# A change to a kernel

A Trainium2 kernel in raw Bass. Each change is traced through the code before it is run; then its result is given, and at the end why.

## The inputs

From the reference program:

~~~python
kernel_name = 'mk_xattn_ffn_d1_seqx_r8_0ba293'
~~~

The reference program's inputs, by name, type and shape:

~~~text
x: float32 [32, 64, 512]
ctx_4096: float32 [32, 64, 512]
L0_xattn_Wq: float32 [64, 64]
L0_xattn_bq: float32 [64]
L0_xattn_Wk: float32 [64, 64]
L0_xattn_bk: float32 [64]
L0_xattn_Wv: float32 [64, 64]
L0_xattn_bv: float32 [64]
L0_xattn_Wo: float32 [64, 64]
L0_xattn_bo: float32 [64]
L0_ffn_gate_w: int32 [512, 1792]
L0_ffn_gate_z: int32 [4, 1792]
L0_ffn_gate_s: float32 [4, 1792]
L0_ffn_up_w: int32 [512, 1792]
L0_ffn_up_z: int32 [4, 1792]
L0_ffn_up_s: float32 [4, 1792]
L0_ffn_down_w: int32 [1792, 512]
L0_ffn_down_z: int32 [14, 512]
L0_ffn_down_s: float32 [14, 512]
~~~

## The kernel

This version passes the check below. Parts that the changes do not touch are left out, as marked.

~~~python
from contextlib import ExitStack
import concourse.bass as bass
from concourse import mybir
F32 = mybir.dt.float32
F32R = mybir.dt.float32r
I32 = mybir.dt.int32
ALU = mybir.AluOpType
ACT = mybir.ActivationFunctionType
AX_X = mybir.AxisListType.X
P = 128
EPS = 1e-5
def xattn_ffn(nc, x, ctx, Wq, bq, Wk, bk, Wv, bv, Wo, bo,
              gate_w, gate_z, gate_s, up_w, up_z, up_s, down_w, down_z, down_s, out):
    B, D, L = x.shape
    Lh = 64
    NC = L // P
    NT = B * D // P
    I = gate_w.shape[1]
    NG = L // P
    NI = I // P
    CT = 4
    NCH = NT // CT
# ... lines 23 to 26 left out
    PRE = CT
# ... lines 28 to 65 left out
    before = {k: p for p, k in zip([("A", PRE - 1)] + burst_seq, burst_seq)}
    ring = [("X", t) for t in range(PRE)]
    for q in range(PLACES):
        if down_at(q):
            n, b = down_at(q)
            ring.append(("D", n, b))
# ... lines 72 to 77 left out
    ring.append(("YB", NC - 1))
    slot = {u: i for i, u in enumerate(ring)}
    wide = slot["D", *down_at(PER * (NCH - 1))]
    wide += (2 - wide) % 4
    pieces = []
    for i in range(NI // 2):
        pieces += [("gu", 0, i), ("gu", 1, i)]
        if i >= 1:
            pieces.append(("d", 0, i - 1))
    pieces.append(("d", 0, NI // 2 - 1))
# ... lines 88 to 93 stand in the diff
    def by_vector(k):
        return k >= EARLY and k % 2 == 0
    def zeros_at(k):
        return k % 4 if k < 8 else 2 + k % 2
    zeros_so_far = [sum(zeros_at(i) == zeros_at(k) for i in range(k + 1)) for k in range(NP)]
# ... lines 99 to 103 left out
    with ExitStack() as keep:
        def sem(name):
            return keep.enter_context(nc.semaphore(name))
        def sb(name, shape, dt=F32, stack=keep):
            return stack.enter_context(nc.sbuf_tensor(name, shape, dt))
        x_sb = sb("x_sb", [P, NT, L])
        xT = sb("xT", [P, 2, 2, NG, CR], F32R)
        with ExitStack() as s1:
            wgu_in = sb("wgu_in", [P, 2, NG, I], I32, s1)
            wd_in = sb("wd_in", [P, NI, L], I32, s1)
        wgu = sb("wgu", [P, 2, NG, I], F32R)
        wd = sb("wd", [P, NI, L], F32R)
        with ExitStack() as s2:
            z_in = sb("z_in", [P, 4, 2 * CR], I32, s2)
        yT0 = sb("yT0", [P, NC, CR])
        yT1 = sb("yT1", [P, NC, CR])
# ... lines 120 to 123 left out
        with ExitStack() as s4:
            sg = sb("sg", [P, 2, NG, NI], F32, s4)
# ... lines 126 to 134 left out
        wraw = xn2[0:D, 0, 0:4 * D].rearrange("o (m i) -> o m i", m=4)
        s_raw = xn2[:, 1, 0:2 * P].rearrange("r (a p) -> r a p", a=2)
        b_row = xn2[0:1, 1, 2 * P:2 * P + 4 * D].rearrange("a (m o) -> a m o", m=4)
        ones = xn2[0:1, 0, 2 * P:3 * P]
        qkT = sb("qkT", [P, 2, 2 * NC * D])
        v_sb = sb("v_sb", [P, 2, 2, 4 * Lh])
        e_sb = sb("e_sb", [P, 2, 2, NC, D])
        aT = sb("aT", [P, 2, 4 * D])
        ident = sb("ident", [P, P])
        wT = sb("wT", [P, 4, D])
        warm = sb("warm", [P, 1])
        bqk = sb("bqk", [P, 2, D])
        bvo = sb("bvo", [P, 2])
        ratio = sb("ratio", [P, 2, NG - 1, NI])
        half_g = sb("half_g", [P, NI])
        last_u = sb("last_u", [P, NI])
        sd = sb("sd", [P, NI, NC])
        st6 = sb("st6", [P, 2, 6])
        mv = sb("mv", [P, 2, NT, 2])
        ve = sb("ve", [P, 2, NT])
        rs = sb("rs", [P, 2, NT])
        nm = sb("nm", [P, 2, NT])
        power = sb("power", [P, 1])
        mx = sb("mx", [P, 2 * NC])
        sm = sb("sm", [P, 2 * NC])
        ri = sb("ri", [P, 2 * NC])
        banks = keep.enter_context(nc.psum_tensor("banks", [P, 8, 512], F32))
        G_BANK, U_BANK, RING_BANK = (0, 2), (1, 3), 4
        s_wsm, s_wsm2, s_bias, s_bvo, s_sc, s_id, s_warm = (
            sem(n) for n in ("s_wsm", "s_wsm2", "s_bias", "s_bvo", "s_sc", "s_id", "s_warm"))
        s_x = [sem(f"s_xin{t}") for t in range(NT)]
        s_ctxp = [sem(f"s_ctxp{t}") for t in range(PRE)]
        s_ctx = [sem(f"s_ctx{i}") for i in range(2)]
# ... lines 168 to 175 stand in the diff
        s_rs = [sem(f"s_rs{m}") for m in range(2)]
        s_nm = [sem(f"s_nm{m}") for m in range(2)]
        s_xn, s_xnp, s_xn2, s_xn2p, s_pr = (sem(n) for n in ("s_xn", "s_xnp", "s_xn2", "s_xn2p", "s_pr"))
        s_bQK, s_bS, s_bV, s_bM, s_bA = (sem(n) for n in ("s_bQK", "s_bS", "s_bV", "s_bM", "s_bA"))
        s_qk, s_mx, s_sub, s_exp, s_sum, s_ri, s_p = (
            sem(n) for n in ("s_qk", "s_mx", "s_sub", "s_exp", "s_sum", "s_ri", "s_p"))
        s_v, s_aT, s_x1 = sem("s_v"), sem("s_aT"), sem("s_x1")
        s_full, s_free, s_xhi = sem("s_full"), sem("s_free"), sem("s_xhi")
        s_G = [sem(f"s_G{i}") for i in range(2)]
        s_U = [sem(f"s_U{i}") for i in range(2)]
        s_Gs = [sem(f"s_Gs{i}") for i in range(2)]
        s_Us = [sem(f"s_Us{i}") for i in range(2)]
        s_tanh, s_gt, s_uf, s_h, s_hi, s_lo = (
            sem(n) for n in ("s_tanh", "s_gt", "s_uf", "s_h", "s_hi", "s_lo"))
        s_lastn, s_lastX, s_lasthi, s_lastlo = (sem(n) for n in ("s_lastn", "s_lastX", "s_lasthi", "s_lastlo"))
        s_out = sem("s_out")
# ... lines 192 to 196 left out
        def wait_ctx(eng, t):
            if t < PRE:
                eng.wait_ge(s_ctxp[t], 16)
            else:
# ... lines 201 to 207 stand in the diff
        def unit_bank(u):
            if slot[u] < PRE:
                return RING_BANK
# ... lines 211 to 219 left out
        def piece_z(k):
            zt = z_in[:, zeros_at(k), :]
            return zt.rearrange("p (g n) -> p g n", g=NG if pieces[k][0] == "gu" else 2)
# ... lines 223 to 229 left out
        def flat(a):
            return a[:, :, :, :].rearrange("p m g t -> p (m g t)")
        block = keep.enter_context(nc.Block())
        @block.sync
        def _(sync):
            def load_x(t):
                sync.dma_start(x_sb[:, t, :], xf[:, t, :]).then_inc(s_x[t], 16)
            def load_ctx(t):
                if t < PRE:
                    sync.dma_start(ctx_pre[:, t, :], cf[:, t, :]).then_inc(s_ctxp[t], 16)
                    return
                if t >= PRE + 2:
                    sync.wait_ge(s_bV, t - 1)
                sync.dma_start(ctx_sb[:, t % 2, :], cf[:, t, :]).then_inc(s_ctx[t % 2], 16)
# ... lines 244 to 250 left out
            def load_zeros(k):
                where, m, i = pieces[k]
                last = zeros_last(k)
                if last is not None and by_vector(last):
                    sync.wait_ge(s_deqv, 2 * ready(last)[0])
                elif last is not None:
                    sync.wait_ge(s_dif, ready(last)[1])
                if where == "gu":
                    z = (gate_z, up_z)[m][:, 2 * i * P:(2 * i + 2) * P]
                else:
# ... lines 261 to 288 stand in the diff
                load_zeros(k)
                if 4 <= k < 4 + NT - PRE - 2:
                    load_x(PRE - 2 + k)
            for c in range(1, NCH):
                for t in range(CT * c + 6, min(CT * c + 10, NT)):
                    load_ctx(t)
                for t in range(CT * (c - 1), CT * c):
                    sync.wait_ge(s_free, slot["Y", t] + 1)
                    sync.dma_start(of[:, t, :], x_sb[:, t, :]).then_inc(s_out, 16)
            for b in range(NC):
                sync.wait_ge(s_free, slot["YB", b] + 1)
                cols = slice(b * P, (b + 1) * P)
                sync.dma_start(of[:, NT - CT:, cols], x_sb[:, NT - CT:, cols]).then_inc(s_out, 16)
            sync.wait_ge(s_out, 16 * NT)
        @block.gpsimd
        def _(pool):
            pool.memset(ident[:, :], 0.0).then_inc(s_id, 1)
            pool.wait_ge(s_id, 1)
            pool.affine_select(out=ident[:, :], in_=ident[:, :], compare_op=ALU.not_equal, fill=1.0,
# ... lines 308 to 313 left out
            def rstd(m, t):
                pool.wait_ge(s_ve[m], t + 1)
                pool.tensor_tensor(rs[:, m, t:t + 1], ve[:, m, t:t + 1], power[:, :], ALU.pow).then_inc(s_rs[m], 1)
            def weigh(t):
                pool.wait_ge(s_ri, t + 1)
                e = e_sb[:, t % 2, :, :, :].rearrange("p h c e -> p (h c) e")
                pool.tensor_tensor(e, e, ri[:, :].unsqueeze(2).to_broadcast([P, 2 * NC, D]), ALU.mult).then_inc(s_p, 1)
            def norm1(t):
                pool.wait_ge(s_nm[0], t + 1)
                pool.wait_ge(s_bQK, t - 1)
                pool.tensor_scalar(xn[:, t % 2, :], x_sb[:, t, :], rs[:, 0, t:t + 1], nm[:, 0, t:t + 1],
                                   ALU.mult, ALU.add).then_inc(s_xnp, 1)
            def norm2(t):
                pool.wait_ge(s_nm[1], t + 1)
                pool.wait_ge(s_full, slot["X", t - 2] + 1)
                pool.tensor_scalar(xn2[:, t % 2, :], x_sb[:, t, :], rs[:, 1, t:t + 1], nm[:, 1, t:t + 1],
                                   ALU.mult, ALU.add).then_inc(s_xn2p, 1)
            def less_zeros(k):
                pool.wait_ge(s_w[k], 16)
                wait_zeros(pool, k)
                pool.tensor_tensor(piece_of(wgu_in, wd_in, k), piece_of(wgu_in, wd_in, k), piece_z(k),
                                   ALU.subtract).then_inc(s_dif, 1)
# ... lines 336 to 340 left out
            def high(n):
                pool.wait_ge(s_h, n + 1)
                if n >= 2:
                    pool.wait_ge(s_full, slot["D", n - 2, NC - 1] + 1)
# ... lines 345 to 351 left out
            def raised():
                pool.wait_ge(s_pr, 3)
                pool.tensor_copy(sp_[:, :, :, :], fl[:, :, :].unsqueeze(2).to_broadcast([P, 2, NG, NI])).then_inc(s_low, 1)
            def ratios():
                pool.wait_ge(s_pr, 6)
                pool.tensor_tensor(ratio[:, :, :, :], sp_[:, :, 0:NG - 1, :], ab[:, :, 1:NG, :], ALU.mult).then_inc(s_low, 1)
# ... lines 358 to 380 stand in the diff
                    rstd(0, norm1_at[1][q])
                if q in norm2_at[1]:
                    rstd(1, norm2_at[1][q])
                if q in norm2_at[3]:
                    norm2(norm2_at[3][q])
                if q in norm1_at[3]:
                    norm1(norm1_at[3][q])
                if q - 4 in sv_after:
                    weigh(sv_after[q - 4])
                if at and at[1] == NG - 1:
# ... lines 391 to 394 left out
                if q in piece_after and not by_vector(piece_after[q]):
                    less_zeros(piece_after[q])
        @block.scalar
        def _(act):
            def load(s, dst, src):
                act.dma_start(dst, src).then_inc(s, 16)
# ... lines 401 to 407 stand in the diff
            load(s_wsm2, wraw[:, 3, :], Wo)
            def normalise(dst, m, t):
                act.wait_ge(s_nm[m], t + 1)
                return act.activation(dst, x_sb[:, t, :], ACT.Identity, bias=nm[:, m, t:t + 1],
                                      scale=rs[:, m, t:t + 1])
            def norm1(t):
                if t >= 2:
                    act.wait_ge(s_bQK, t - 1)
# ... lines 416 to 422 stand in the diff
            def take_v(t):
                act.wait_ge(s_bV, t + 1)
                if t >= PRE:
                    act.wait_ge(s_bS, t + 1)
                if t >= 2:
                    act.wait_ge(s_bA, t - 1)
                act.activation(v_sb[:, t % 2, :, :], banks[:, 6:8, 256:512], ACT.Identity,
                               bias=bvo[:, 0:1]).then_inc(s_v, 1)
            def power_of(t):
                act.wait_ge(s_sub, t + 1)
                act.activation(e_sb[:, t % 2, :, :, :], e_sb[:, t % 2, :, :, :], ACT.Exp, scale=SCALE).then_inc(s_exp, 1)
            def take_a(t):
                act.wait_ge(s_bM, t + 1)
                if t >= 1:
                    act.wait_ge(s_bA, t)
                if t >= PRE:
                    act.wait_ge(s_x1, t)
                act.copy(aT[:, :, :], banks[:, 6:8, 0:256]).then_inc(s_aT, 1)
            def take_x(t):
                act.wait_ge(s_full, slot["X", t] + 1)
                c = t // CT
                if c >= 2:
                    act.wait_ge(s_U[1], 2 * NI * (c - 1))
                cols = slice(t % CT * P, (t % CT + 1) * P)
                act.copy(xT[:, c % 2, 0, :, cols], blocks(unit_bank(("X", t)))).then_inc(s_xhi, 1)
            def convert(k):
                act.wait_ge(s_dif, ready(k)[1])
                act.copy(piece_of(wgu, wd, k), piece_of(wgu_in, wd_in, k)).then_inc(s_deqa, 1)
            def rescale(n, g):
                it = n % NI
                for bank, full, done, m in ((G_BANK[n % 2], s_G, s_Gs, 0), (U_BANK[n % 2], s_U, s_Us, 1)):
                    act.wait_ge(full[n % 2], NG * (n // 2) + g + 1)
                    act.activation(banks[:, bank, :], banks[:, bank, :], ACT.Copy,
                                   scale=ratio[:, m, g, it:it + 1]).then_inc(done[n % 2], 1)
            def gate(n):
                it = n % NI
                act.wait_ge(s_G[n % 2], NG * (n // 2 + 1))
                if n >= 2:
                    act.wait_ge(s_lo, n - 1)
                act.activation(t_sb[:, n % 2, :], banks[:, G_BANK[n % 2], :], ACT.Tanh,
                               scale=half_g[:, it:it + 1]).then_inc(s_tanh, 1)
            def take_u(n):
                it = n % NI
                act.wait_ge(s_U[n % 2], NG * (n // 2 + 1))
                if n >= 1:
                    act.wait_ge(s_h, n)
                act.activation(u_sb[:, :], banks[:, U_BANK[n % 2], :], ACT.Copy,
                               scale=last_u[:, it:it + 1]).then_inc(s_uf, 1)
            def high(n):
                act.wait_ge(s_h, n + 1)
                act.wait_ge(s_full, slot["D", n - 2, NC - 1] + 1)
# ... lines 474 to 502 stand in the diff
            for h, done in enumerate((s_lastn, s_xn2)):
                cols = slice(2 * h * P, (2 * h + 2) * P)
                act.activation(xn2[:, t % 2, cols], x_sb[:, t, cols], ACT.Identity, bias=nm[:, 1, t:t + 1],
                               scale=rs[:, 1, t:t + 1]).then_inc(done, 1)
            for h, done in enumerate((s_lasthi, s_xhi)):
                act.wait_ge((s_lastX, s_full)[h], (1, PRE)[h])
                g = slice(2 * h, 2 * h + 2)
                act.copy(xT[:, 0, 0, g, t * P:(t + 1) * P], blocks(RING_BANK + h)[:, g, :]).then_inc(done, 1)
            convert(PRE - 1)
            act.wait_ge(s_prep, 1)
            for q in range(PLACES):
                at = step_at(q)
                if at and at[1] < NG - 1:
# ... lines 516 to 521 left out
                if q in sv_after:
                    take_v(sv_after[q])
                if q - 3 in sv_after:
                    power_of(sv_after[q - 3])
                if q - 1 in mix_after:
                    take_a(mix_after[q - 1])
                if q in x_after:
                    take_x(x_after[q])
                if q - 4 in piece_after and not by_vector(piece_after[q - 4]):
                    convert(piece_after[q - 4])
        @block.tensor
        def _(pe):
            HALVES = [slice(i * D, (i + 1) * D) for i in range(2)]
            TURNS = [(0, 0), (0, 1), (1, 0), (1, 1)]
            def project(t):
# ... lines 537 to 542 left out
                for m, src in enumerate((xn[:, t % 2, :], ctx_of(t))):
                    for c in range(NC):
                        for b, hp in TURNS:
                            r, k = HALVES[b], HALVES[hp]
                            h = 2 * c + hp
                            mm = pe.matmul(banks[k, at + b, (m * NC + c) * D:(m * NC + c + 1) * D],
                                           src[r, h * Lh:(h + 1) * Lh], wT[r, m, :], start=True, stop=True)
                mm.then_inc(s_bQK, 1)
            def score(t):
                at = pair("S", t)
                pe.wait_ge(s_qk, 2 * (t + 1))
                for c in range(NC):
                    for hp, b in TURNS:
                        r, o = HALVES[hp], HALVES[b]
                        mm = pe.matmul(banks[o, at + hp, c * D:(c + 1) * D], qkT[r, b, c * D:(c + 1) * D],
                                       qkT[r, b, (NC + c) * D:(NC + c + 1) * D], start=True, stop=True)
                mm.then_inc(s_bS, 1)
            def values(t):
                wait_ctx(pe, t)
                for b, g in TURNS:
                    r, o = HALVES[b], HALVES[g]
                    mm = pe.matmul(banks[o, 6 + b, 256:512], wT[r, 2, :], ctx_of(t)[r, g * 256:(g + 1) * 256],
                                   start=True, stop=True)
                mm.then_inc(s_bV, 1)
            def mix(t):
                pe.wait_ge(s_p, t + 1)
                for j in range(NC):
                    for b, g in TURNS:
                        r, o = HALVES[b], HALVES[g]
                        h = NC * g + j
                        mm = pe.matmul(banks[o, 6 + b, j * D:(j + 1) * D], e_sb[r, t % 2, h % 2, h // 2, :], wT[r, 3, :],
                                       start=True, stop=True)
                mm.then_inc(s_bM, 1)
            def apply(t):
                at = pair("A", t)
                pe.wait_ge(s_aT, t + 1)
                pe.wait_ge(s_v, t + 1)
                for j in range(NC):
                    for g, b in TURNS:
                        r, o = HALVES[g], HALVES[b]
                        mm = pe.matmul(banks[o, at + g, 256 + j * Lh:256 + (j + 1) * Lh],
                                       aT[r, b, j * D:(j + 1) * D], v_sb[r, t % 2, b, j * Lh:(j + 1) * Lh],
                                       start=True, stop=True)
                mm.then_inc(s_bA, 1)
            def free_slot(u):
                if freed_for(u) > 0:
                    pe.wait_ge(s_free, freed_for(u))
                if slot[u] == wide:
                    pe.wait_ge(s_x1, NT)
                return banks[:, unit_bank(u), :]
            def turn_x(t):
                bank = free_slot(("X", t))
                if t < PRE:
                    pe.wait_ge(s_xn2, t + 1)
                else:
                    pe.wait_ge(s_xn2p, t - PRE + 1)
                for g in range(NG):
                    mm = pe.transpose(bank[:, g * P:(g + 1) * P], xn2[:, t % 2, g * P:(g + 1) * P], ident[:, :])
                mm.then_inc(s_full, 1)
            def turn_y(t):
                c, i = divmod(t, CT)
                bank = free_slot(("Y", t))
                pe.wait_ge(s_free, slot["D", NI * (c + 1) - 1, NC - 1] + 1)
                for b in range(NC):
                    mm = pe.transpose(bank[:, b * P:(b + 1) * P], yT[c % 2][:, b, i * P:(i + 1) * P], ident[:, :])
                mm.then_inc(s_full, 1)
            def turn_last(b):
                bank = free_slot(("YB", b))
                pe.wait_ge(s_free, slot["D", NS - 1, b] + 1)
                for i in range(CT):
                    mm = pe.transpose(bank[:, i * P:(i + 1) * P], yT[(NCH - 1) % 2][:, b, i * P:(i + 1) * P],
                                      ident[:, :])
                mm.then_inc(s_full, 1)
            def gate_up(n, g):
                c, it = divmod(n, NI)
                if g == 0:
                    if n == 0:
                        pe.wait_ge(s_free, PRE - 1)
                        pe.wait_ge(s_lastlo, 1)
                    elif it == 0:
# ... lines 623 to 632 stand in the diff
                                                  (U_BANK[n % 2], s_U, s_Us, s_uf, 1)):
                    if g:
                        pe.wait_ge(done[n % 2], (NG - 1) * (n // 2) + g)
# ... lines 636 to 638 left out
                    pe.matmul(banks[:, bank, :], w, xT[:, c % 2, 0, g, :], start=g == 0, stop=False,
                              skip_group_check=True)
                    pe.matmul(banks[:, bank, :], w, xT[:, c % 2, 1, g, :], start=False, stop=True,
                              skip_group_check=True).then_inc(full[n % 2], 1)
            def down(n, b):
                it = n % NI
                bank = free_slot(("D", n, b))
                if b == 0:
                    pe.wait_ge(s_lo, n + 1)
                    if n < NI and n % 2 == 0:
# ... lines 649 to 652 left out
            def wait_burst(kind, t):
                if kind == "QK":
                    pe.wait_ge(s_qk, 2 * (t + 1))
                elif kind == "SV":
                    pe.wait_ge(s_sub, t + 1)
                    pe.wait_ge(s_v, t + 1)
                elif kind == "A":
                    pe.wait_ge(s_x1, t + 1)
                else:
                    pe.wait_ge(s_aT, t + 1)
            def stir(n, bank=RING_BANK + 1):
                while n > 0:
                    k = min(n, NC)
                    pe.matmul(blocks(bank)[:, 0:k, :], ident[:, :], ident[:, :].unsqueeze(1).to_broadcast([P, k, P]),
# ... lines 667 to 673 stand in the diff
                    mm = pe.matmul(banks[r, 4, m * D:(m + 1) * D], wraw[:, m, :], ident[0:D, 0:D], start=True, stop=True)
            mm.then_inc(s_tr, 1)
            pe.wait_ge(s_id, 4)
            pe.wait_ge(s_bias, 32)
            pe.matmul(banks[:, 7, 0:2 * D], ones, b_row[:, 0:2, :], start=True, stop=True).then_inc(s_brow, 1)
# ... lines 679 to 685 stand in the diff
            for m in range(2, 4):
                for r in HALVES:
                    mm = pe.matmul(banks[r, 7, m * D:(m + 1) * D], wraw[:, m, :], ident[0:D, 0:D], start=True, stop=True)
            pe.wait_ge(s_bvo, 32)
            for m in range(2):
# ... lines 691 to 726 stand in the diff
                for g in range(2 * h, 2 * h + 2):
# ... lines 728 to 734 stand in the diff
                if down_at(q):
                    n, b = down_at(q)
                    down(n, b)
                    if n == NS - 1 and b >= 1:
                        turn_last(b - 1)
                if q in x_after:
                    turn_x(x_after[q])
                if q in y_after:
                    turn_y(y_after[q])
                if q in burst_after:
                    kind, t = burst_after[q]
                    wait_burst(*before[kind, t])
                    if kind == "QK":
                        project(t)
                    elif kind == "SV":
                        values(t)
                        score(t)
                    elif kind == "A":
                        apply(t)
                    else:
                        if kind == "MA":
                            apply(t - 1)
                        mix(t)
            turn_last(NC - 1)
        @block.vector
        def _(dve):
            def stats(m, t):
                if m == 0:
                    dve.wait_ge(s_x[t], 16)
                else:
                    dve.wait_ge(s_x1, t + 1)
                dve.bn_stats(st6[:, m, :], x_sb[:, t, :]).then_inc(s_st[m], 1)
                dve.wait_ge(s_st[m], t + 1)
                dve.bn_aggr(mv[:, m, t, :], st6[:, m, :]).then_inc(s_ag[m], 1)
                dve.wait_ge(s_ag[m], t + 1)
                dve.tensor_scalar(ve[:, m, t:t + 1], mv[:, m, t, 1:2], EPS, None, ALU.add).then_inc(s_ve[m], 1)
            def shift(m, t):
                dve.wait_ge(s_rs[m], t + 1)
                dve.tensor_scalar(nm[:, m, t:t + 1], mv[:, m, t, 0:1], rs[:, m, t:t + 1], -1.0,
                                  ALU.mult, ALU.mult).then_inc(s_nm[m], 1)
            def take_qk(t, b):
                at = pair("QK", t)
                dve.wait_ge(s_bQK, t + 1)
                if t >= 1:
                    dve.wait_ge(s_bS, t)
                q = qkT[:, b, :].rearrange("p (m c o) -> p m c o", m=2, c=NC)
                s = banks[:, at + b, :].rearrange("p (m c o) -> p m c o", m=2, c=NC)
                dve.tensor_tensor(q, s, bqk[:, :, :].unsqueeze(2).to_broadcast([P, 2, NC, D]), ALU.add).then_inc(s_qk, 1)
            def scores(t):
                at = pair("S", t)
                return banks[:, at:at + 2, 0:256].rearrange("p h (c e) -> p h c e", e=D)
            def heads(a):
                return a[:, :].rearrange("p (h c) -> p h c", h=2)
            def most(t):
                dve.wait_ge(s_bS, t + 1)
                if t >= PRE:
                    dve.wait_ge(s_v, t + 1)
                dve.tensor_reduce(heads(mx), scores(t), AX_X, ALU.max).then_inc(s_mx, 1)
            def less_max(t):
                dve.wait_ge(s_mx, t + 1)
                if t >= 2:
                    dve.wait_ge(s_bM, t - 1)
                dve.tensor_tensor(e_sb[:, t % 2, :, :, :], scores(t), heads(mx).unsqueeze(3).to_broadcast([P, 2, NC, D]),
# ... lines 798 to 803 stand in the diff
                dve.reciprocal(ri[:, :], sm[:, :]).then_inc(s_ri, 1)
            def residual(t):
                at = pair("A", t)
                dve.wait_ge(s_bA, t + 1)
                if t >= PRE and t % CT < CT - 1:
                    dve.wait_ge(s_bM, t + 2)
                x = x_sb[:, t, :].rearrange("p (g l) -> p g l", g=2)
                dve.scalar_tensor_tensor(x, banks[:, at:at + 2, 256:512], bvo[:, 1:2], x,
                                         ALU.add, ALU.add).then_inc(s_x1, 1)
            def rest_x(t):
                dve.wait_ge(s_xhi, t + 1)
                c = t // CT
                cols = slice(t % CT * P, (t % CT + 1) * P)
                dve.tensor_tensor(xT[:, c % 2, 1, :, cols], blocks(unit_bank(("X", t))),
                                  xT[:, c % 2, 0, :, cols].bitcast(F32), ALU.subtract).then_inc(s_free, 1)
            def less_zeros(k, half):
                dve.wait_ge(s_w[k], 16)
                wait_zeros(dve, k)
                n = (NG if pieces[k][0] == "gu" else 2) // 2
                g = slice(half * n, (half + 1) * n)
                dve.tensor_tensor(piece_of(wgu, wd, k)[:, g, :], piece_of(wgu_in, wd_in, k)[:, g, :],
                                  piece_z(k)[:, g, :], ALU.subtract).then_inc(s_deqv, 1)
            def prepare():
                dve.wait_ge(s_scl, 2)
                dve.scalar_tensor_tensor(flat(ab), flat(sg), -1.0, flat(sg), ALU.mult, ALU.max).then_inc(s_pr, 1)
                dve.wait_ge(s_pr, 1)
                dve.tensor_reduce(fl[:, :, :], ab[:, :, :, :].rearrange("p m g t -> p m t g"),
                                  AX_X, ALU.max).then_inc(s_pr, 1)
                dve.wait_ge(s_pr, 2)
                dve.tensor_scalar(fl[:, :, :], fl[:, :, :], 2.0 ** -30, 1e-37, ALU.mult, ALU.max).then_inc(s_pr, 1)
# ... lines 834 to 843 stand in the diff
                t = t_sb[:, n % 2, :]
                dve.wait_ge(s_tanh, n + 1)
                dve.scalar_tensor_tensor(t, t, 1.0, banks[:, G_BANK[n % 2], :], ALU.add, ALU.mult).then_inc(s_gt, 1)
            def take_down(n, b):
                c, it = divmod(n, NI)
                u = ("D", n, b)
                y = yT[c % 2][:, b, :]
                bank = banks[:, unit_bank(u), :]
                dve.wait_ge(s_full, slot[u] + 1)
                if it == 0:
                    if c <= 1 and b == 0:
                        wait_weights(dve, NP - 1 if c else 5)
                    dve.tensor_scalar(y, bank, sd[:, it, b:b + 1], None, ALU.mult).then_inc(s_free, 1)
                    return
                dve.wait_ge(s_free, slot["D", n - 1, b] + 1)
                dve.scalar_tensor_tensor(y, bank, sd[:, it, b:b + 1], y, ALU.mult, ALU.add).then_inc(s_free, 1)
            def add_y(t):
                dve.wait_ge(s_full, slot["Y", t] + 1)
                dve.tensor_tensor(x_sb[:, t, :], banks[:, unit_bank(("Y", t)), :], x_sb[:, t, :],
                                  ALU.add).then_inc(s_free, 1)
            def add_last(b):
                dve.wait_ge(s_full, slot["YB", b] + 1)
# ... lines 866 to 928 stand in the diff
                    gated(at[0])
                if down_at(q):
                    n, b = down_at(q)
# ... lines 932 to 934 left out
                if q in x_after:
                    rest_x(x_after[q])
                if q in y_after:
                    add_y(y_after[q])
                if q - 1 in qk_after:
                    take_qk(qk_after[q - 1], 0)
                if q - 2 in qk_after:
                    take_qk(qk_after[q - 2], 1)
                if q - 1 in sv_after:
                    most(sv_after[q - 1])
                if q - 2 in sv_after:
                    less_max(sv_after[q - 2])
                if q - 4 in sv_after:
                    invert(sv_after[q - 4])
                if q in res_after:
                    residual(res_after[q])
                if q in norm2_at[0]:
                    stats(1, norm2_at[0][q])
                if q in norm2_at[2]:
                    shift(1, norm2_at[2][q])
                if q in norm1_at[0]:
                    stats(0, norm1_at[0][q])
                if q in norm1_at[2]:
                    shift(0, norm1_at[2][q])
                if q in piece_after and by_vector(piece_after[q]):
                    less_zeros(piece_after[q], 0)
# ... lines 961 to 979 left out
~~~

## The check

Each version is built for the chip and then run in the instruction-level simulator with its race detector on. The run must end, and the outputs must be finite and agree with the reference within bounds. A version can fail by a data race, a semaphore race, a deadlock, NaN or inf, wrong values, a read of memory that it has not written, or a refusal by the build. The simulator fills memory that was never written with NaN and refuses most reads of bytes that still belong to an earlier tile.

## Change 1, to the kernel above

~~~diff
--- before.py
+++ after.py
@@ -88,6 +88,7 @@
     piece_at = {p: k for k, p in enumerate(pieces)}
     NP = len(pieces)
     EARLY = 4
+    PACED = 5
     piece_after = {q: EARLY + i for i, q in enumerate((0, 2, 4, 9, 11, 14, 19, 21, 25, 27, 32, 33, 37, 38, 43, 44, 47))}
     half_after = {q + 1: k for q, k in piece_after.items()}
     assert len(piece_after) == NP - EARLY
@@ -168,8 +169,8 @@
         s_w = [sem(f"s_w{k}") for k in range(NP)]
         s_zp = [sem(f"s_zp{i}") for i in range(4)]
         s_dif, s_deqa, s_deqv = sem("s_dif"), sem("s_deqa"), sem("s_deqv")
-        s_tr, s_wT, s_prep, s_scl, s_low, s_brow, s_bqk = (
-            sem(n) for n in ("s_tr", "s_wT", "s_prep", "s_scl", "s_low", "s_brow", "s_bqk"))
+        s_tr, s_tr2, s_trs, s_wT, s_prep, s_scl, s_low, s_brow, s_bqk = (
+            sem(n) for n in ("s_tr", "s_tr2", "s_trs", "s_wT", "s_prep", "s_scl", "s_low", "s_brow", "s_bqk"))
         s_st = [sem(f"s_st{m}") for m in range(2)]
         s_ag = [sem(f"s_ag{m}") for m in range(2)]
         s_ve = [sem(f"s_ve{m}") for m in range(2)]
@@ -201,7 +202,7 @@
                 eng.wait_ge(s_ctx[t % 2], 16 * ((t - PRE) // 2 + 1))
         def pair(kind, t):
             if kind == "QK":
-                return 0 if t <= PRE else 6
+                return 0 if t < PRE else 2 if t == PRE else 6
             return 2 if t < PRE and kind == "S" else 6
         def blocks(bank):
             return banks[:, bank, :].rearrange("p (c r) -> p c r", c=NC)
@@ -261,28 +262,26 @@
                     z = down_z[2 * i:2 * i + 2, :]
                 sync.dma_start(piece_z(k), z.partition_broadcast(P)).then_inc(s_zp[zeros_at(k)], 16)
             CTX_AT = {9: PRE + 2, 11: PRE + 3, 15: PRE + 4, 18: PRE + 5}
+            sync.dma_start(wraw[:, 1, :], Wk).then_inc(s_wsm, 16)
             for t in range(2):
                 load_x(t)
                 load_ctx(t)
             load_x(2)
+            load_x(3)
             sync.dma_start(s_raw[0:NG * NI, 0, :], gate_s.rearrange("g (t p) -> (g t) p", p=P)).then_inc(s_sc, 16)
             sync.dma_start(s_raw[NG * NI:2 * NG * NI, 0, :],
                            up_s.rearrange("g (t p) -> (g t) p", p=P)).then_inc(s_sc, 16)
             sync.dma_start(s_raw[0:NI * NC, 1, :], down_s.rearrange("g (t p) -> (g t) p", p=P)).then_inc(s_sc, 16)
             load_ctx(2)
-            load_x(3)
-            for k in range(EARLY):
+            load_ctx(3)
+            for k in range(PACED):
                 load_w(k)
-                if 1 <= k < 3:
-                    (load_ctx if k == 1 else load_x)(k + 2)
+                load_zeros(k)
+                if k >= 1:
+                    (load_x if k % 2 else load_ctx)(PRE + (k - 1) // 2)
                 sync.wait_ge(s_w[k], 16)
-                load_zeros(k)
-                if k == 2:
-                    load_ctx(PRE)
                 wait_zeros(sync, k)
-            load_x(PRE + 1)
-            load_ctx(PRE + 1)
-            for k in range(EARLY, NP):
+            for k in range(PACED, NP):
                 load_w(k)
                 if k in CTX_AT:
                     load_ctx(CTX_AT[k])
@@ -358,23 +357,23 @@
                 pool.tensor_scalar(half_g[:, :], sp_[:, 0, NG - 1, :], 0.5, None, ALU.mult).then_inc(s_low, 1)
                 pool.wait_ge(s_low, 3)
                 pool.tensor_tensor(last_u[:, :], half_g[:, :], sp_[:, 1, NG - 1, :], ALU.mult).then_inc(s_prep, 1)
-            rstd(0, 0)
-            rstd(0, 1)
-            rstd(0, 2)
-            for j in range(PRE):
-                weigh(j)
-                if j == 0:
-                    raised()
-                if j >= 1:
-                    rstd(1, j - 1)
-                if j + 3 <= PRE:
-                    rstd(0, j + 3)
-                if j < PRE - 1:
-                    less_zeros(j)
-                if j == 2:
-                    ratios()
-            rstd(1, PRE - 1)
-            less_zeros(PRE - 1)
+            for t in range(PRE):
+                rstd(0, t)
+            weigh(0)
+            less_zeros(0)
+            raised()
+            weigh(1)
+            rstd(1, 0)
+            less_zeros(1)
+            weigh(2)
+            rstd(1, 1)
+            weigh(3)
+            less_zeros(2)
+            rstd(1, 2)
+            rstd(0, 4)
+            rstd(1, 3)
+            ratios()
+            less_zeros(3)
             for q in range(PLACES):
                 at = step_at(q)
                 if q in norm1_at[1]:
@@ -401,7 +400,6 @@
             act.wait_ge(s_warm, 1)
             act.activation(warm[:, 0:1], warm[:, 0:1], ACT.Exp)
             load(s_wsm, wraw[:, 0, :], Wq)
-            load(s_wsm, wraw[:, 1, :], Wk)
             for m, v in enumerate((bq, bk)):
                 load(s_bias, b_row[:, m, :], v.rearrange("(a o) -> a o", a=1))
             load(s_wsm2, wraw[:, 2, :], Wv)
@@ -416,7 +414,8 @@
                 normalise(xn[:, t % 2, :], 0, t).then_inc(s_xn, 1)
             def norm2(t):
                 if t < 2:
-                    act.wait_ge(s_tr, t + 2)
+                    act.wait_ge(s_tr2, 1)
+                    act.wait_ge(s_trs, 1)
                 else:
                     act.wait_ge(s_full, slot["X", t - 2] + 1)
                 normalise(xn2[:, t % 2, :], 1, t).then_inc(s_xn2, 1)
@@ -474,29 +473,35 @@
                 act.copy(hr[:, n % 2, 0, :], t_sb[:, n % 2, :]).then_inc(s_hi, 1)
             norm1(0)
             norm1(1)
-            for j in range(PRE):
-                power_of(j)
-                if j + 2 <= PRE:
-                    norm1(j + 2)
-                if j >= 2:
-                    norm2(j - 2)
-                if j == 0:
-                    act.wait_ge(s_tr, 3)
-                    ng = 2 * NG * NI
-                    act.copy(flat(sg), banks[:, 4, 0:ng]).then_inc(s_scl, 1)
-                    act.copy(sd[:, :, :].rearrange("p g c -> p (g c)"), banks[:, 4, ng:ng + NI * NC]).then_inc(s_scl, 1)
-                if j == 0:
-                    act.wait_ge(s_wT, 3)
-                take_v(j)
-                if j >= 2:
-                    take_x(j - 2)
-                take_a(j)
-                if 1 <= j < PRE - 1:
-                    convert(j - 1)
-                if j == PRE - 1:
-                    norm2(j - 1)
-            take_x(PRE - 2)
-            convert(PRE - 2)
+            act.wait_ge(s_trs, 1)
+            ng = 2 * NG * NI
+            act.copy(flat(sg), banks[:, 4, 0:ng]).then_inc(s_scl, 1)
+            act.copy(sd[:, :, :].rearrange("p g c -> p (g c)"), banks[:, 4, ng:ng + NI * NC]).then_inc(s_scl, 1)
+            norm1(2)
+            power_of(0)
+            act.wait_ge(s_wT, 3)
+            take_v(0)
+            norm1(3)
+            take_a(0)
+            power_of(1)
+            take_v(1)
+            convert(0)
+            take_a(1)
+            power_of(2)
+            take_v(2)
+            norm2(0)
+            power_of(3)
+            take_a(2)
+            take_x(0)
+            norm2(1)
+            convert(1)
+            take_v(3)
+            take_x(1)
+            take_a(3)
+            convert(2)
+            norm2(2)
+            norm1(4)
+            take_x(2)
             t = PRE - 1
             act.wait_ge(s_nm[1], PRE)
             act.wait_ge(s_full, slot["X", PRE - 3] + 1)
@@ -623,10 +628,8 @@
                         pe.wait_ge(s_free, slot["X", CT * c + CT - 1] + 1)
                     if c == 0 and it % 2 == 0:
                         wait_weights(pe, piece_at["gu", 1, it // 2])
-                    if n == 0:
+                    if n == 1:
                         pe.wait_ge(s_qk, 2 * (PRE + 1))
-                    if n == 1:
-                        pe.wait_ge(s_sub, PRE)
                 if n == 0 and g == 2:
                     pe.wait_ge(s_free, PRE)
                 for bank, full, done, last, m in ((G_BANK[n % 2], s_G, s_Gs, s_gt, 0),
@@ -667,7 +670,7 @@
                               start=True, stop=True)
                     n -= k
             pe.wait_ge(s_id, 2)
-            stir(8)
+            stir(6)
             pe.wait_ge(s_wsm, 32)
             for m in range(2):
                 for r in HALVES:
@@ -679,7 +682,11 @@
             stir(1)
             pe.wait_ge(s_wT, 1)
             project(0)
-            stir(5)
+            pe.wait_ge(s_sc, 48)
+            ng, nd = 2 * NG * NI, NI * NC
+            pe.transpose(banks[:, 4, 0:ng], s_raw[0:ng, 0, :], ident[0:ng, 0:ng])
+            pe.transpose(banks[:, 4, ng:ng + nd], s_raw[0:nd, 1, :], ident[0:nd, 0:nd]).then_inc(s_trs, 1)
+            stir(1)
             score(0)
             project(1)
             pe.wait_ge(s_wsm2, 32)
@@ -691,36 +698,58 @@
                 for r in HALVES:
                     mm = pe.matmul(banks[r, 7, 4 * D + m:4 * D + m + 1], b_row[:, 2 + m, :], ones[:, 0:1],
                                    start=True, stop=True)
-            mm.then_inc(s_tr, 1)
-            pe.wait_ge(s_sc, 48)
-            ng, nd = 2 * NG * NI, NI * NC
-            pe.transpose(banks[:, 4, 0:ng], s_raw[0:ng, 0, :], ident[0:ng, 0:ng])
-            pe.transpose(banks[:, 4, ng:ng + nd], s_raw[0:nd, 1, :], ident[0:nd, 0:nd]).then_inc(s_tr, 1)
-            for j in range(PRE):
-                if j + 1 < PRE:
-                    stir(1)
-                    pe.wait_ge(s_sub, j + 1)
-                    score(j + 1)
-                if j + 2 <= PRE:
-                    pe.wait_ge(s_qk, 2 * (j + 2))
-                    project(j + 2)
-                if j == 0:
-                    pe.wait_ge(s_wT, 3)
-                else:
-                    stir(1 if j < PRE - 1 else 2)
-                    pe.wait_ge(s_x1, j)
-                values(j)
-                if j >= 2:
-                    if j == 2:
-                        pe.wait_ge(s_scl, 2)
-                    turn_x(j - 2)
-                stir(2)
-                pe.wait_ge(s_v, j + 1)
-                mix(j)
-                stir(2)
-                apply(j)
-            turn_x(PRE - 2)
-            stir(10)
+            mm.then_inc(s_tr2, 1)
+            stir(2)
+            pe.wait_ge(s_qk, 4)
+            project(2)
+            pe.wait_ge(s_wT, 3)
+            values(0)
+            stir(1)
+            pe.wait_ge(s_sub, 1)
+            score(1)
+            pe.wait_ge(s_v, 1)
+            mix(0)
+            stir(2)
+            apply(0)
+            stir(2)
+            pe.wait_ge(s_x1, 1)
+            values(1)
+            stir(1)
+            pe.wait_ge(s_qk, 6)
+            project(3)
+            pe.wait_ge(s_sub, 2)
+            score(2)
+            stir(2)
+            pe.wait_ge(s_v, 2)
+            mix(1)
+            stir(2)
+            apply(1)
+            stir(1)
+            pe.wait_ge(s_sub, 3)
+            score(3)
+            pe.wait_ge(s_x1, 2)
+            values(2)
+            stir(3)
+            pe.wait_ge(s_v, 3)
+            mix(2)
+            pe.wait_ge(s_scl, 2)
+            turn_x(0)
+            stir(1)
+            apply(2)
+            stir(2)
+            pe.wait_ge(s_x1, 3)
+            values(3)
+            turn_x(1)
+            stir(1)
+            pe.wait_ge(s_v, 4)
+            mix(3)
+            stir(2)
+            apply(3)
+            stir(3)
+            turn_x(2)
+            pe.wait_ge(s_sub, PRE)
+            project(PRE)
+            stir(1)
             pe.wait_ge(s_free, PRE - 1)
             for h, (n, done) in enumerate(((s_lastn, s_lastX), (s_xn2, s_full))):
                 pe.wait_ge(n, (1, PRE)[h])
@@ -728,7 +757,7 @@
                     mm = pe.transpose(banks[:, RING_BANK + h, g * P:(g + 1) * P],
                                       xn2[:, (PRE - 1) % 2, g * P:(g + 1) * P], ident[:, :])
                 mm.then_inc(done, 1)
-            stir(3, U_BANK[1])
+            stir(3, U_BANK[0])
             for q in range(PLACES):
                 if step_at(q):
                     gate_up(*step_at(q))
@@ -798,6 +827,8 @@
                                   ALU.subtract).then_inc(s_sub, 1)
             def invert(t):
                 dve.wait_ge(s_exp, t + 1)
+                if t == PRE - 1:
+                    dve.wait_ge(s_p, t)
                 dve.tensor_reduce(sm[:, :].rearrange("p (h c) -> p h c", h=2), e_sb[:, t % 2, :, :, :],
                                   AX_X, ALU.add).then_inc(s_sum, 1)
                 dve.wait_ge(s_sum, t + 1)
@@ -834,10 +865,10 @@
                 dve.wait_ge(s_pr, 3)
                 dve.tensor_tensor(big[:, :, :, :], ab[:, :, :, :], fl[:, :, :].unsqueeze(2).to_broadcast([P, 2, NG, NI]),
                                   ALU.is_ge).then_inc(s_pr, 1)
+            def divide():
                 dve.wait_ge(s_pr, 4)
                 dve.wait_ge(s_low, 1)
                 dve.copy_predicated(flat(sp_), flat(big), flat(sg)).then_inc(s_pr, 1)
-            def divide():
                 dve.wait_ge(s_pr, 5)
                 dve.reciprocal(flat(ab), flat(sp_)).then_inc(s_pr, 1)
             def gated(n):
@@ -866,63 +897,73 @@
                 y = x_sb[:, NT - CT:, b * P:(b + 1) * P]
                 dve.tensor_tensor(y, blocks(unit_bank(("YB", b))), y, ALU.add).then_inc(s_free, 1)
             dve.memset(warm[:, 0:1], 0.0).then_inc(s_warm, 1)
-            stats(0, 0)
-            shift(0, 0)
             def take_w(i):
-                dve.wait_ge(s_tr, i + 1)
+                dve.wait_ge((s_tr, s_tr2)[i], 1)
                 m = slice(2 * i, 2 * i + 2)
                 dve.tensor_copy(wT[:, m, :], banks[:, 4 + 3 * i, 2 * i * D:(2 * i + 2) * D].rearrange(
                     "p (m o) -> p m o", m=2)).then_inc(s_wT, 1)
-            stats(0, 1)
+            stats(0, 0)
             take_w(0)
-            shift(0, 1)
+            shift(0, 0)
             dve.wait_ge(s_brow, 1)
             dve.tensor_copy(bqk[:, :, :].rearrange("p m o -> p (m o)"), banks[:, 7, 0:2 * D]).then_inc(s_bqk, 1)
+            stats(0, 1)
+            stats(0, 2)
             dve.wait_ge(s_bqk, 1)
             take_qk(0, 0)
             take_qk(0, 1)
-            stats(0, 2)
-            for j in range(PRE):
-                most(j)
-                if j + 2 <= PRE:
-                    shift(0, j + 2)
-                less_max(j)
-                if j + 1 < PRE:
-                    take_qk(j + 1, 0)
-                    take_qk(j + 1, 1)
-                if j == 0:
-                    take_w(1)
-                    dve.tensor_copy(bvo[:, :], banks[:, 7, 4 * D:4 * D + 2]).then_inc(s_wT, 1)
-                    dve.wait_ge(s_wT, 3)
-                else:
-                    residual(j - 1)
-                if j >= 3:
-                    rest_x(j - 3)
-                invert(j)
-                if j == 0:
-                    prepare()
-                if j == 1:
-                    divide()
-                if j >= 1:
-                    stats(1, j - 1)
-                if j + 3 <= PRE:
-                    stats(0, j + 3)
-                if j == PRE - 1:
-                    rest_x(j - 2)
-                if j >= 1:
-                    shift(1, j - 1)
-            take_qk(PRE, 0)
-            residual(PRE - 1)
-            stats(1, PRE - 1)
-            rest_x(PRE - 2)
-            shift(1, PRE - 1)
-            take_qk(PRE, 1)
+            shift(0, 1)
+            stats(0, 3)
+            most(0)
+            shift(0, 2)
+            less_max(0)
+            take_qk(1, 0)
+            take_w(1)
+            dve.tensor_copy(bvo[:, :], banks[:, 7, 4 * D:4 * D + 2]).then_inc(s_wT, 1)
+            invert(0)
+            take_qk(1, 1)
+            shift(0, 3)
+            prepare()
+            most(1)
+            dve.wait_ge(s_wT, 3)
+            residual(0)
+            less_max(1)
+            take_qk(2, 0)
+            take_qk(2, 1)
+            invert(1)
+            stats(1, 0)
+            most(2)
+            take_qk(3, 0)
+            less_max(2)
+            take_qk(3, 1)
+            residual(1)
+            invert(2)
+            most(3)
+            shift(1, 0)
+            less_max(3)
+            stats(1, 1)
+            invert(3)
+            shift(1, 1)
+            residual(2)
+            rest_x(0)
+            stats(1, 2)
+            stats(0, 4)
+            rest_x(1)
+            shift(1, 2)
+            residual(3)
+            shift(0, 4)
+            stats(1, 3)
+            divide()
+            shift(1, 3)
+            rest_x(2)
+            take_qk(4, 0)
             for h in range(2):
                 dve.wait_ge((s_lasthi, s_xhi)[h], (1, PRE)[h])
                 g, cols = slice(2 * h, 2 * h + 2), slice((PRE - 1) * P, PRE * P)
                 dve.tensor_tensor(xT[:, 0, 1, g, cols], blocks(RING_BANK + h)[:, g, :],
                                   xT[:, 0, 0, g, cols].bitcast(F32),
                                   ALU.subtract).then_inc((s_lastlo, s_free)[h], 1)
+            take_qk(4, 1)
             for q in range(PLACES):
                 at = step_at(q)
                 if at and at[1] == NG - 1:
~~~

### Trace

1. The hunks in order.
 - `PACED = 5` is added beside `EARLY = 4`.
 - `s_tr` is split into `s_tr`, `s_tr2`, `s_trs`.
 - `pair("QK", 4)` moves to banks 2 and 3.
 - The sync queue gains the Wk load, moves x 3 and ctx 3, lets the paced loop run k = 0..4, and starts the main loop at `PACED`.
 - The Pool prologue is unrolled with a new order of `rstd`, `weigh`, `less_zeros`, `raised`, `ratios`.
 - ACT loses the Wk load; its `norm2` waits on `s_tr2`, `s_trs`; its prologue is unrolled.
 - `gate_up` moves the `s_qk` wait to n = 1 and drops the `s_sub` wait.
 - The PE prologue is unrolled, the `s_raw` transposes move ahead, and the last `stir` goes to `U_BANK[0]` (bank 1).
 - `invert` gains a wait on `s_p`, `copy_predicated` moves into `divide`, and the DVE prologue is unrolled.

2. Semaphore split. `take_w` uses `(s_tr, s_tr2)[i]` at 1: `s_tr` gets 1 after the Wq/Wk matmuls, `s_tr2` gets 1 after the `bvo` matmuls, `s_trs` gets 1 on the second `s_raw` transpose. The Trainium skill's TensorE page states that MATMULs complete in program order, so an increment on the last of a group covers the earlier ones. `norm2(0)` and `norm2(1)` overwrite `xn2`, which holds `wraw`, `s_raw` and `b_row`; their waits on `s_tr2` and `s_trs` cover all those PE reads. Closed.

3. Wk load on sync. `s_wsm` receives 16 from ACT (Wq) and 16 from sync (Wk), and PE waits for 32, the full total. No partial count is consumed, so two queues sharing it do no harm.

4. QK at t = 4 in banks 2 and 3. These held score(3), read by `most(3)` and `less_max(3)`. PE has `pe.wait_ge(s_sub, PRE)` before `project(PRE)`, and `s_sub` = 4 is the increment of `less_max(3)`. The next writer of banks 2 and 3 is gate_up n = 1, which now waits `s_qk` 10, met by `take_qk(4, 1)`. Bank 1 for the last stir held project(3); `score(3)` waits `s_qk` 8, after both `take_qk(3, ...)`. Closed.

5. Bank 4. `take_w(0)` reads columns 0:128; `project(0)` follows `pe.wait_ge(s_wT, 1)`, and the `s_raw` transposes follow that. ACT reads bank 4 after `s_trs`; `turn_x(0)` has `pe.wait_ge(s_scl, 2)` in front. Closed.

6. Banks 6 and 7. `values(0)` overwrites the `bvo` columns 256, 257 only after `s_wT` 3, which the `bvo` copy raises. `mix(t)` follows `s_v` t+1; `apply(t)` waits `s_aT`; `values(t+1)` waits `s_x1` t+1. Those keep ACT, DVE and PE apart there.

7. Does `invert` overwrite `ri` while Pool's `weigh` still reads it? For t = 1 and 2, DVE has passed `residual(t-1)`, which waits `s_bA` t; apply(t-1) follows mix(t-1), which waits `s_p` t. For t = 3 `residual(2)` now comes after `invert(3)`, and the added `dve.wait_ge(s_p, t)` at 3 covers weigh(2). Closed by that line.

8. Prologue cycles. ACT `power_of(3)` needs `s_sub` 4; `less_max(3)` needs `s_bM` 2 and score(3), both on PE ahead of mix(2). DVE `shift(1, 0)` before it needs `rstd(1, 0)`, which Pool issues after weigh(1). ACT `take_a(2)` needs weigh(2), fed by `invert(2)`, ahead of `less_max(3)` on DVE. `ratios` needs `s_pr` 6 from `divide`; before `divide` DVE needs `rstd(1, 2)` and `rstd(0, 4)`, both issued on Pool before `ratios`. `raised` needs only `s_pr` 3. No cycle in the printed lines.

9. Sync loads of x, old program. x 0, 1, 2 and 3 come first; k = 2 of the early loop gives `load_x(4)`; then `load_x(PRE + 1)` is x 5. The main loop `range(EARLY, NP)` runs `if 4 <= k < 4 + NT - PRE - 2: load_x(PRE - 2 + k)`: k = 4 gives x 6, k = 5 gives x 7, and k = NT - 3 gives x NT - 1. Each tile loads once.

10. Sync loads of x, new program. x 0 to 3 come first. The paced loop does `(load_x if k % 2 else load_ctx)(PRE + (k - 1) // 2)`: k = 1 is x 4, k = 2 is ctx 4, k = 3 is x 5, k = 4 is ctx 5. The main loop is `range(PACED, NP)`, starting at k = 5, and its unchanged tail line gives `load_x(7)` first. Which trip loads x 6? It needed k = 4 in the main loop, and k = 4 now belongs to the paced loop, whose body has no such line. No printed line issues `load_x(6)`. Lines 244 to 250 are left out, but they stood unchanged beside a program that already loaded x 6 at k = 4.

11. Does tile 6 exist? `CTX_AT` loads ctx up to PRE + 5 = 9, and NT is a multiple of CT = 4, so NT is at least 12. The other k = 4 work survives: `load_w(4)` and `load_zeros(4)` are in the paced loop, and ctx loads at k = 9, 11, 15, 18 remain.

12. Consequence. `s_x[6]` has one incrementer, `load_x(6)`. `stats(0, t)` begins with `dve.wait_ge(s_x[t], 16)`, so `stats(0, 6)`, reached through `norm1_at[0]` in the place loop, waits for a count that stays 0. The schedule table is left out, but tile 6 must be normalised to be projected. DVE runs its stream in order, so later `s_free`, `s_x1` and `s_nm` stop; PE, ACT and Pool then stop, and sync stalls at `s_free`. The wait also keeps the unwritten tile from being read first.

13. Weighing. The prologue's reuse of banks, `xn2` and `ri` is closed by waits. The lost x 6 load is certain on every schedule and ends in a wait that nothing can satisfy. The forecast is a hang.

Verdict before the run: it deadlocks (chance of passing: 3 in 100).

### Result

The version deadlocked.

~~~text
DeadlockException: Deadlock detected!
simulate(): machine quiescent with 28 timeline(s) still parked — deadlock:
  core 0 I-103: parked on SemWait { wait: SyncWait { sync_type: semaphore, id: 156, ant_name: Some("s_deqv"), wait_mode: sem_ge_imm, wait_value: Some(4), wait_reg: None }, receive_overhead_ns: 0 }
  core 0 I-267: parked on SemWait { wait: SyncWait { sync_type: semaphore, id: 170, ant_name: Some("s_ve0"), wait_mode: sem_ge_imm, wait_value: Some(7), wait_reg: None }, receive_overhead_ns: 35 }
  core 0 I-2715: parked on SemWait { wait: SyncWait { sync_type: semaphore, id: 208, ant_name: Some("s_gt"), wait_mode: sem_ge_imm, wait_value: Some(1), wait_reg: None }, receive_overhead_ns: 29 }
  core 0 I-6195: parked on SemWait { wait: SyncWait { sync_type: semaphore, id: 113, ant_name: Some("s_xin6"), wait_mode: sem_ge_imm, wait_value: Some(16), wait_reg: None }, receive_overhead_ns: 7 }
[cut]
~~~

## Trying a fix

Steps 10 and 12 of the trace found this fault: DVE is parked on s_xin6 at 16, Pool on s_ve0 at 7, which is rstd(0, 6), and sync on s_deqv at 4. A repair must issue tile 6's load exactly once. Placing it just before the main loop leaves the other loads in their order.

~~~diff
--- before.py
+++ after.py
@@ -282,4 +282,5 @@
                 sync.wait_ge(s_w[k], 16)
                 wait_zeros(sync, k)
+            load_x(PRE + 2)
             for k in range(PACED, NP):
                 load_w(k)
~~~

The new line loads x 6 after the paced loop loaded x 4 and 5, and k = 5 in the main loop still continues with x 7, so each tile is loaded once and s_xin6 reaches 16. The load has no wait of its own and precedes the sync waits of the main loop. The parked positions show that DVE, Pool and PE had finished their prologues. The remaining risk is a race or a wait later in the place loop, which the deadlock hid. Chance of passing: 86 in 100.

The patched version passed the check.

The run confirms that loading x 6 ends the deadlock and that no second fault shows under this check; the patched version was not run on a chip. The patch cures the fault and gives up no part of the change. The paced loop's last trip could hold the load too. That `s_deqv` at 4 is sync's wait and that PE had finished its prologue are guesses at left-out lines: `ready` and the waits on `s_gt` are not printed.

## Why change 1 failed

A wait for a count can end only if the program issues the increments that make up the count, and each `s_x[t]` is raised only by `load_x(t)`. Before the change the main loop's start at `EARLY` and the literal 4 in its bound agreed, so its first trip loaded the tile after those sent earlier. By the code a chip would hang as well: the semaphore's only increment is never issued (not run).

The trace in hindsight. The forecast was right, and by the real cause. Steps 10 and 12 decided it: the one found the missing load, the other named the very wait that the message prints. Step 12 is loose in one detail: sync does not stall at `s_free`. Its `s_free` waits come after the main loop, and `load_zeros` in that loop can wait on `s_deqv`, which fits the parked wait for 4. Steps 10 and 12 leaned on left-out lines 244 to 250 and on the unseen schedule tables; the parked wait settles both doubts. Steps 4 to 8, on banks, `ri` and prologue cycles, fit the patched version, which keeps those lines and passed.

To carry over. When a change moves the boundary between two loops that share out indexed loads, list the index each trip loads in both loops and check that every index is still loaded once, above all where an offset or bound keeps the old boundary as a literal.
